# A change to a kernel

A Trainium2 kernel in Tile for eight cores. Each change is traced through the code before it is run; then its result is given, and at the end why.

## The inputs

From the reference program:

~~~python
kernel_name = 'mk_perceiver_d1_seqx_r4_b5b664'
~~~

The reference program's inputs, by name, type and shape, before any split over the cores:

~~~text
x: bfloat16 [64, 64, 256]
ctx_768: bfloat16 [64, 256, 192]
L0_xattn_Wq: bfloat16 [256, 512]
L0_xattn_Wk: bfloat16 [192, 512]
L0_xattn_Wv: bfloat16 [192, 512]
L0_xattn_Wo: bfloat16 [512, 256]
L0_xattn_bo: bfloat16 [256]
L0_attn_Wq: bfloat16 [256, 256]
L0_attn_bq: bfloat16 [256]
L0_attn_Wk: bfloat16 [256, 256]
L0_attn_bk: bfloat16 [256]
L0_attn_Wv: bfloat16 [256, 256]
L0_attn_bv: bfloat16 [256]
L0_attn_Wo: bfloat16 [256, 256]
L0_attn_bo: bfloat16 [256]
L0_attn_rw: bfloat16 [16, 16, 64]
L0_ffn_router_w: bfloat16 [256, 8]
L0_ffn_w_in: bfloat16 [8, 256, 256]
L0_ffn_b_in: bfloat16 [8, 256]
L0_ffn_w_out: bfloat16 [8, 256, 256]
L0_ffn_b_out: bfloat16 [8, 256]
~~~

## The kernel

This version passes the check below. Parts that the changes do not touch are left out, as marked.

~~~python
import concourse.bass as bass
import concourse.tile as tile
from concourse import libnrt, mybir
F32 = mybir.dt.float32
BF16 = mybir.dt.bfloat16
ALU = mybir.AluOpType
ACTF = mybir.ActivationFunctionType
AX = mybir.AxisListType
ET = mybir.EngineType
_CORES = ("core_a", "core_b", "hbm")
NT = 4
BIG = -3.0e38
def input_shard_spec():
    return {"x": (_CORES, None, None), "ctx_768": (_CORES, None, None)}
ARRIVAL = {("ctx", 0): 2650, "wk": 4200, ("x", 0): 4100, "wv": 5200, "wq": 6000, ("ctx", 1): 6600, ("x", 1): 7000,
           ("ctx", 2): 8200, ("ctx", 3): 8200, "bo": 8400, "wo": 9200, "bo2": 9400, "rw": 9600, "lb": 9800, "lWk": 10200,
           "lWq": 10600, "lWv": 11000, "bv": 11200, "lWo": 11600, "rt": 11800, "bout": 12000, ("win", 0): 13600, "bin": 14400,
           ("wout", 0): 16000, ("win", 1): 17600, ("wout", 1): 19200}
CH = {"q": (0, 8000), "c": (0, 3000, 12000, 15000), "a": (0, 3000, 12000, 15000), "l": (0, 12000), "r": (0, 12000), "e": (0, 12000)}
class Bank:
    def __init__(self, dt=F32, tag="m"):
        self.dt, self.tag, self.t = dt, tag, None
class Step:
    def __init__(self, opts, r, w, alloc, free, chain):
        self.opts, self.r, self.w, self.alloc, self.free, self.chain = opts, r, w, alloc, free, chain
        self.deps, self.users, self.end, self.rank = set(), [], None, 0.0
class Plan:
    BANKS = {"m": 7, "y": 1}
    LAT = 110.0
    def __init__(self):
        self.steps, self.writers, self.at = [], {}, {}
    def add(self, opts, r=(), w=(), alloc=(), free=(), chain=0.0):
        s = Step(opts, r, w, alloc, free, chain)
        for k in r:
            s.deps.update(self.writers.get(k, ()))
        for k in w:
            self.writers.setdefault(k, []).append(s)
        for d in s.deps:
            d.users.append(s)
        self.steps.append(s)
        return s
    def order(self):
        for s in reversed(self.steps):
            dur = min(o[0] for o in s.opts.values())
            s.rank = dur + max((u.rank + self.LAT for u in s.users), default=0.0)
        free_at = {}
        banks = {k: [0.0] * n for k, n in self.BANKS.items()}
        left, done, out = list(self.steps), set(), []
        while left:
            best = None
            for s in left:
# ... lines 52 to 62 left out
                for eng, (dur, fn) in s.opts.items():
                    start = max(ready, free_at.get(eng, 0.0))
                    key = (start, s.chain - s.rank) if len(s.opts) == 1 else (start, s.chain - s.rank + 1e-3 * dur)
                    if best is None or key < best[0]:
                        best = (key, s, eng, dur, fn, start)
            key, s, eng, dur, fn, start = best
            s.end = start + dur
            free_at[eng] = s.end
            for b in s.alloc:
                av = banks[b.tag]
# ... lines 73 to 79 left out
def kernel(tc, ins, outs):
    nc = tc.nc
    out = outs[0]
    V, S, G, P, D = nc.vector, nc.scalar, nc.gpsimd, nc.tensor, nc.sync
# ... lines 84 to 88 left out
    ):
        def bcast(nm):
            bc[nm] = cst.tile([128, 256], BF16, name="bc_" + nm)
            D.dma_start(out=bc[nm][:], in_=ins[nm][:].unsqueeze(0).to_broadcast([128, 256]))
        def load_lw(nm):
            lw[nm] = cst.tile([128, 2, 256], BF16, name="l" + nm)
            D.dma_start(out=lw[nm][:], in_=ins["L0_attn_" + nm][:, :].rearrange("(k p) e -> p k e", p=128))
        bc, lw = {}, {}
        ctx = cst.tile([128, 8, 2, 192], BF16, name="ctx")
        ctxv = ins["ctx_768"][:, :, :].rearrange("b (p u) c -> p b u c", u=2)
        x_sb = cst.tile([128, NT, 256], BF16, name="x_sb")
        xv = ins["x"][:, :, :].rearrange("(t b) i d -> (b i) t d", t=NT)
        wk_sb = cst.tile([128, 2, 512], BF16, name="wk_sb")
        wv_sb = cst.tile([128, 2, 512], BF16, name="wv_sb")
        wq_sb = cst.tile([128, 2, 512], BF16, name="wq_sb")
# ... lines 104 to 114 left out
        wo_sb = cst.tile([128, 4, 256], BF16, name="wo_sb")
        D.dma_start(out=wo_sb[:], in_=ins["L0_xattn_Wo"][:, :].rearrange("(k p) e -> p k e", p=128))
        bcast("L0_attn_bo")
        rw_sb = cst.tile([128, 2, 64], BF16, name="rw_sb")
        D.dma_start(out=rw_sb[:], in_=ins["L0_attn_rw"][:, :, :].rearrange("(m h) d f -> (h d) m f", m=2))
        lb = cst.tile([128, 2, 2], BF16, name="lb")
        for i, nm in enumerate(("bq", "bk")):
# ... lines 122 to 127 left out
        rt_sb = cst.tile([128, 2, 8], BF16, name="rt_sb")
        D.dma_start(out=rt_sb[:], in_=ins["L0_ffn_router_w"][:, :].rearrange("(k p) e -> p k e", p=128))
        bout = cst.tile([8, 256], BF16, name="bout")
        D.dma_start(out=bout[:], in_=ins["L0_ffn_b_out"][:, :])
        win = cst.tile([128, 8, 2, 256], BF16, name="win")
        wout = cst.tile([128, 8, 2, 256], BF16, name="wout")
        bin_b = cst.tile([128, 8, 2], BF16, name="bin_b")
# ... lines 135 to 139 left out
        ident = cst.tile([128, 128], BF16, name="ident")
        mhalf = cst.tile([128, NT], F32, name="mhalf")
        v_sb = cst.tile([128, 16, 8, 65], BF16, name="v_sb")
        vext = [cst.tile([128, 16, 17], BF16, name=f"vext{t}") for t in range(NT)]
        kvbd = [cst.tile([128, 2, 8, 34], BF16, name=f"kvbd{t}") for t in range(NT)]
        m8 = [(cst.tile([128, 8], F32, name=f"m8_{t}"), cst.tile([128, 14], F32, name=f"lgx{t}")) for t in range(NT)]
        sel = cst.tile([8, 8, 128], BF16, name="sel")
        par = cst.tile([128, 2], F32, name="par")
        rwbd = cst.tile([128, 2, 128], BF16, name="rwbd")
        lbf = cst.tile([128, 2, 2], F32, name="lbf")
        binf = cst.tile([128, 8, 2], F32, name="binf")
        ctxT = cst.tile([128, NT, 2, 512], BF16, name="ctxT")
        kT = cst.tile([128, NT, 4, 512], BF16, name="kT")
        xnT = kp_.tile([128, 2, 512], BF16, name="xnT")
        qT = kp_.tile([128, 4, 512], BF16, name="qT")
        xb = kp_.tile([128, NT, 256], F32, name="xb")
        x1 = kp_.tile([128, NT, 256], F32, name="x1")
        x1b = kp_.tile([128, NT, 256], F32, name="x1b")
        xn2T = kp_.tile([128, 2, 512], BF16, name="xn2T")
        rden = kp_.tile([128, NT, 8], F32, name="rden")
        x2 = kp_.tile([128, NT, 256], F32, name="x2")
        xn3T = kp_.tile([128, 2, 512], BF16, name="xn3T")
        gT = kp_.tile([8, 512], BF16, name="gT")
        osb = [kp_.tile([128, 256], BF16, name=f"osb{t}") for t in range(NT)]
        plan = Plan()
        dma = plan.at
        box = {}
        def tile_of(key, shape, dt=BF16, pool=None, tag=None, bufs=None):
            if key not in box:
                nm = "_".join(str(k) for k in key) if isinstance(key, tuple) else key
                box[key] = (pool or kp_).tile(shape, dt, name=nm, **({"tag": tag, "bufs": bufs} if tag else {}))
            return box[key]
        def claim(b):
            if b.t is None:
                b.t = ps.tile([128, 512 if b.dt is F32 else 1024], b.dt, tag=b.tag, name="bank_" + b.tag, bufs=Plan.BANKS[b.tag])
            return b.t
        def pe(dur, fn, r, w, alloc=(), free=(), chain=0.0):
            plan.add({"PE": (dur, fn)}, r, w, alloc, free, chain)
        def act(cols, fn, r, w, free=(), chain=0.0):
            plan.add({"ACT": (55 + 0.835 * cols, fn)}, r, w, (), free, chain)
        def dve(dur, fn, r, w, free=(), chain=0.0):
            plan.add({"DVE": (dur, fn)}, r, w, (), free, chain)
        def pool(dur, fn, r, w, chain=0.0):
            plan.add({"POOL": (dur, fn)}, r, w, (), (), chain)
        def evac(cols, dst, src, r, w, free=(), chain=0.0, fast=False):
            plan.add({"ACT": (55 + 0.835 * cols, lambda: S.copy(dst(), src())),
                      "DVE": ((cols / (2 if fast else 1) + 62) / 0.96, lambda: V.tensor_copy(dst(), src()))}, r, w, (), free, chain)
        SM = 80.0
        def constants():
# ... lines 189 to 191 left out
            G.affine_select(out=ident[:], in_=ident[:], compare_op=ALU.not_equal, fill=1.0, base=0,
                            pattern=[[-1, 128]], channel_multiplier=1)
            b = Bank()
            for _ in range(8):
                P.matmul(claim(b)[:], warm[:, 0:128], warm[:], start=True, stop=True)
            V.memset(mhalf[:], -0.5)
            V.memset(v_sb[:, :, :, 64:65], 1.0)
            for t in range(NT):
                V.memset(vext[t][:, :, 16:17], 1.0)
                V.memset(m8[t][0][:, 2:8], BIG)
                V.memset(m8[t][1][:, 8:14], BIG)
            for t in range(NT):
                V.memset(kvbd[t][:], 0.0)
            V.memset(sel[:], 0.0)
        def late_constants():
            def seldiag():
                G.affine_select(out=sel[:], in_=sel[:], compare_op=ALU.not_equal, fill=1.0, base=0,
                                pattern=[[-1, 8], [0, 128]], channel_multiplier=1)
            def block_rw():
                idv = ident[:].rearrange("p (a two d) -> p two a d", two=2, d=16)
                for hh in range(2):
                    V.tensor_reduce(out=par[:, hh : hh + 1], in_=idv[:, hh], axis=AX.XY, op=ALU.add)
                    V.tensor_scalar(out=rwbd[:, :, hh * 64 : hh * 64 + 64], in0=rw_sb[:], scalar1=par[:, hh : hh + 1],
                                    scalar2=None, op0=ALU.mult)
            pool(1033, seldiag, (), ["sel"])
            pool(130, lambda: G.tensor_copy(lbf[:], lb[:]), ["lb"], ["lbf"])
            pool(140, lambda: G.tensor_copy(binf[:], bin_b[:]), ["bin"], ["binf"])
            dve(560, block_rw, ["rw"], ["rwbd"])
        def layernorm(src, n, keys_in, keys_out, ch, nm):
            mv = lambda: tile_of((nm, "mv"), [128, n, 2], F32)
            rs = lambda: tile_of((nm, "rs"), [128, n], F32)
            def stats(i):
                st = tile_of((nm, "st", i), [128, 6], F32)
                V.bn_stats(out=st[:], in_=src(i))
                V.bn_aggr(out=mv()[:, i, :], in_=st[:])
            def apply(i):
                V.tensor_scalar(out=tile_of((nm, i), [128, 256])[:], in0=src(i), scalar1=mv()[:, i, 0:1],
                                scalar2=rs()[:, i : i + 1], op0=ALU.subtract, op1=ALU.mult)
            for i in range(n):
                dve(480, lambda i=i: stats(i), [keys_in[i]], [(nm, "mv")], chain=ch)
            dve(SM, lambda: V.tensor_scalar(out=rs()[:], in0=mv()[:, :, 1], scalar1=1e-5, scalar2=None, op0=ALU.add),
                [(nm, "mv")], [(nm, "var")], chain=ch)
            pool(340 + 165 * n, lambda: G.tensor_tensor(out=rs()[:], in0=rs()[:], in1=mhalf[:, 0:n], op=ALU.pow),
                 [(nm, "var")], [(nm, "rs")], chain=ch)
            for i in range(n):
                dve(256, lambda i=i: apply(i), [(nm, "rs")], [keys_out[i]], chain=ch)
        def turn(dst, src, key_in, key_out, ch):
            b = Bank(BF16)
            def go():
                for k in range(2):
                    P.transpose(claim(b)[:, k * 128 : k * 128 + 128], src()[:, k * 128 : k * 128 + 128], ident[:])
            pe(132, go, [key_in], [b], [b], chain=ch)
            evac(256, dst, lambda: b.t[:, 0:256].rearrange("p (k c) -> p k c", k=2), [b], [key_out], [b], ch, fast=True)
        def context(t, ch):
            b = Bank(BF16)
            def turns():
                for ab in range(2):
                    for u in range(4):
                        P.transpose(claim(b)[:, ab * 512 + u * 128 : ab * 512 + u * 128 + 128],
                                    ctx[:, 2 * t + u // 2, u % 2, ab * 64 : ab * 64 + 128], ident[:])
# ... lines 252 to 255 left out
            A, B = lambda: ctxT[:, t, 0, :], lambda: ctxT[:, t, 1, :]
            def keys(g, be, bo):
                pe_, po_ = claim(be), claim(bo)
                ce, co = slice(256 * g, 256 * g + 128), slice(256 * g + 128, 256 * g + 256)
                P.matmul(pe_[:], wk_sb[:, 0, ce], A(), start=True, stop=False)
                P.matmul(po_[:], wk_sb[:, 1, co], B(), start=True, stop=False)
                P.matmul(pe_[:], wk_sb[64:128, 1, ce], B()[64:128], start=False, stop=True)
                P.matmul(po_[:], wk_sb[0:64, 0, co], A()[0:64], start=False, stop=True)
            def values(g, be, bo):
                pe_, po_ = claim(be), claim(bo)
                je, jo = slice(256 * g, 256 * g + 128), slice(256 * g + 128, 256 * g + 256)
                P.matmul(pe_[:], A()[:, je], wv_sb[:, 0, :], start=True, stop=False)
                P.matmul(po_[:], B()[:, jo], wv_sb[:, 1, :], start=True, stop=False)
                P.matmul(pe_[:], B()[64:128, je], wv_sb[64:128, 1, :], start=False, stop=True)
                P.matmul(po_[:], A()[0:64, jo], wv_sb[0:64, 0, :], start=False, stop=True)
            for g in range(2):
                bk = [Bank(), Bank()]
                pe(800, lambda g=g, bk=bk: keys(g, *bk), [("ctxT", t), "wk"], bk, bk, chain=ch)
                for i in range(2):
                    evac(512, lambda g=g, i=i: kT[:, t, 2 * g + i, :], lambda i=i, bk=bk: bk[i].t[:], [bk[i]], [("kT", t)], [bk[i]], ch)
            for g in range(2):
                bv = [Bank(), Bank()]
                pe(800, lambda g=g, bv=bv: values(g, *bv), [("ctxT", t), "wv"], bv, bv, chain=ch)
                for i in range(2):
                    evac(512, lambda g=g, i=i: v_sb[:, 4 * t + 2 * g + i, :, 0:64],
                         lambda i=i, bv=bv: bv[i].t[:].rearrange("p (h d) -> p h d", h=8), [bv[i]], [("v", t)], [bv[i]], ch)
        def queries(hf, ch):
            hs = slice(256 * hf, 256 * hf + 256)
            layernorm(lambda i: x_sb[:, 2 * hf + i, :], 2, [("x", hf)] * 2, [("xn", 2 * hf + i) for i in range(2)], ch, f"ln1_{hf}")
            for i in range(2):
                c = hf * 256 + i * 128
                turn(lambda c=c: xnT[:, :, c : c + 128], lambda i=i: box[f"ln1_{hf}", i], ("xn", 2 * hf + i), ("xnT", hf), ch)
            def project(g, b):
                for pr in range(2):
                    for k in range(2):
                        e0 = (2 * g + pr) * 128
                        P.matmul(claim(b)[:, pr * 256 : pr * 256 + 256], wq_sb[:, k, e0 : e0 + 128], xnT[:, k, hs], start=(k == 0), stop=(k == 1))
            for g in range(2):
                b = Bank()
                pe(524, lambda g=g, b=b: project(g, b), [("xnT", hf), "wq"], [b], [b], chain=ch)
                evac(512, lambda g=g: qT[:, 2 * g : 2 * g + 2, hs], lambda b=b: b.t[:].rearrange("p (r c) -> p r c", r=2), [b], [("qT", hf)], [b], ch)
            for i in range(2):
                t = 2 * hf + i
                pool(623, lambda t=t: G.tensor_tensor(out=xb[:, t, :], in0=x_sb[:, t, :], in1=bc["L0_xattn_bo"][:], op=ALU.add),
                     [("x", hf), "bo"], [("xb", t)], ch)
        def xattn(t, ch):
            P_ = lambda bb: tile_of(("p", t, bb), [128, 2, 2, 4, 64])
            def scores(bb, sp):
                tok = slice(t * 128 + bb * 64, t * 128 + bb * 64 + 64)
                for u in range(2):
                    j0 = bb * 256 + u * 128
                    for pr in range(4):
                        for hh in range(2):
                            r = slice(hh * 64, hh * 64 + 64)
                            c0 = (u * 4 + pr) * 64
                            P.matmul(claim(sp[hh])[:, c0 : c0 + 64], kT[r, t, pr, j0 : j0 + 128], qT[r, pr, tok],
                                     start=True, stop=True, skip_group_check=True)
            for bb in range(2):
                sp = [Bank(), Bank()]
                pe(300, lambda bb=bb, sp=sp: scores(bb, sp), [("kT", t), ("qT", t // 2)], sp, sp, chain=ch)
                for hh in range(2):
                    act(512, lambda bb=bb, hh=hh, sp=sp: S.activation(P_(bb)[:, hh].rearrange("p u r i -> p (u r i)"), sp[hh].t[:], ACTF.Exp, scale=0.125),
                        [sp[hh]], [("p", t)], [sp[hh]], ch)
            o_sb = lambda: tile_of(("o", t), [128, 8, 64])
            def weighted(g, b):
                ov = claim(b)[:, 0:260].rearrange("p (h e) -> p h e", h=4)
                for h4 in range(4):
                    h = 4 * g + h4
                    for u in range(2):
                        for bb in range(2):
                            P.matmul(ov[bb * 64 : bb * 64 + 64, h4, :], P_(bb)[:, h % 2, u, h // 2, :],
                                     v_sb[:, 4 * t + 2 * bb + u, h, :], start=(u == 0), stop=(u == 1), skip_group_check=True)
            def normalise(g, b):
                ov = b.t[:, 0:260].rearrange("p (h e) -> p h e", h=4)
                rd = rden[:, t, 4 * g : 4 * g + 4]
                V.reciprocal(rd, ov[:, :, 64])
                V.tensor_tensor(out=o_sb()[:, 4 * g : 4 * g + 4, :], in0=ov[:, :, 0:64],
                                in1=rd.unsqueeze(2).to_broadcast([128, 4, 64]), op=ALU.mult)
            for g in range(2):
                b = Bank()
                pe(430, lambda g=g, b=b: weighted(g, b), [("p", t), ("v", t)], [b], [b], chain=ch)
                dve(480, lambda g=g, b=b: normalise(g, b), [b], [("o", t)], [b], ch)
            bt, by = Bank(BF16), Bank()
            oT = lambda: tile_of(("oT", t), [128, 4, 128])
            def turns():
                for k in range(4):
                    P.transpose(claim(bt)[:, k * 128 : k * 128 + 128], o_sb()[:, 2 * k : 2 * k + 2, :].rearrange("p h d -> p (h d)"), ident[:])
            def project():
                for k in range(4):
                    P.matmul(claim(by)[:, 0:256], oT()[:, k, :], wo_sb[:, k, :], start=(k == 0), stop=(k == 3))
# ... lines 346 to 352 left out
        def linear(hf, ch):
            hs = slice(hf * 256, hf * 256 + 256)
            kp = lambda: tile_of(("kp", hf), [128, 4, 2, 2, 128])
            qp = lambda: tile_of(("qp", hf), [128, 4, 2, 256])
            A_ = lambda nm: tile_of((nm, hf), [128, 2, 256])
            def project(nm, b):
                for m in range(2):
                    for k in range(2):
                        P.matmul(claim(b)[:, m * 256 : m * 256 + 256], lw[nm][:, k, m * 128 : m * 128 + 128], xn2T[:, k, hs],
                                 start=(k == 0), stop=(k == 1))
            for i, nm in ((1, "Wk"), (0, "Wq")):
                b = Bank()
                pe(524, lambda nm=nm, b=b: project(nm, b), [("xn2T", hf), "l" + nm], [b], [b], chain=ch)
                for m in range(2):
                    plan.add({"ACT": (270, lambda nm=nm, b=b, m=m, i=i: S.activation(A_(nm)[:, m, :], b.t[:, m * 256 : m * 256 + 256], ACTF.Identity, bias=lbf[:, i, m : m + 1])),
                              "DVE": (335, lambda nm=nm, b=b, m=m, i=i: V.tensor_scalar(out=A_(nm)[:, m, :], in0=b.t[:, m * 256 : m * 256 + 256], scalar1=lbf[:, i, m : m + 1], scalar2=None, op0=ALU.add))},
                             [b, "lbf"], [(nm, hf)], (), [b] if m else (), ch)
            def relu(dst, b):
                V.tensor_scalar(out=dst, in0=b.t[:], scalar1=0.0, scalar2=1e-6, op0=ALU.max, op1=ALU.add)
            def kfeat(kb):
                for tt in range(2):
                    for m in range(2):
                        for r in range(4):
                            rs = slice(32 * r, 32 * r + 32)
                            c0 = (tt * 2 + m) * 128
                            P.matmul(claim(kb[r])[:, c0 : c0 + 128], A_("Wk")[rs, m, tt * 128 : tt * 128 + 128], rwbd[rs, m, :],
                                     start=True, stop=True, tile_position=(32 * r, 0))
            def qfeat(qb):
                for m in range(2):
                    for r in range(4):
                        rs = slice(32 * r, 32 * r + 32)
                        P.matmul(claim(qb[r])[:, m * 256 : m * 256 + 256], rwbd[rs, m, :], A_("Wq")[rs, m, :],
                                 start=True, stop=True, tile_position=(32 * r, 0))
            kb = [Bank() for _ in range(4)]
            pe(480, lambda: kfeat(kb), [("Wk", hf), "rwbd"], kb, kb, chain=ch)
            for r in range(4):
                dve(598, lambda r=r: relu(kp()[:, r].rearrange("p t m f -> p (t m f)"), kb[r]), [kb[r]], [("kp", hf)], [kb[r]], ch)
            def values(t, b):
                for k in range(2):
                    P.matmul(claim(b)[:, 0:256], xn2T[:, k, t * 128 : t * 128 + 128], lw["Wv"][:, k, :], start=(k == 0), stop=(k == 1))
# ... lines 393 to 400 left out
            pe(400, lambda: qfeat(qb), [("Wq", hf), "rwbd"], qb, qb, chain=ch)
            for r in range(4):
                dve(598, lambda r=r: relu(qp()[:, r].rearrange("p m f -> p (m f)"), qb[r]), [qb[r]], [("qp", hf)], [qb[r]], ch)
            def kvsum(t, bk):
                for pr in range(8):
                    for bb in range(2):
                        r = slice(bb * 64, bb * 64 + 64)
                        P.matmul(claim(bk[bb])[:, pr * 34 : pr * 34 + 34], kp()[r, pr % 4, t % 2, pr // 4, :],
                                 vext[t][r, 2 * pr : 2 * pr + 2, :].rearrange("p h d -> p (h d)"), start=True, stop=True)
            def reads(t, bn):
                for pr in range(8):
                    for bb in range(2):
                        c = (t % 2) * 128 + bb * 64
                        P.matmul(claim(bn)[bb * 64 : bb * 64 + 64, pr * 34 : pr * 34 + 34], qp()[:, pr % 4, pr // 4, c : c + 64],
                                 kvbd[t][:, bb, pr, :], start=True, stop=True)
            def normalise(t, bn):
                nv = bn.t[:, 0:272].rearrange("p (h e) -> p h e", h=16)
                rn = tile_of(("rn", t), [128, 16], F32)
                V.tensor_scalar(out=rn[:], in0=nv[:, :, 16], scalar1=1e-6, scalar2=None, op0=ALU.add)
                V.reciprocal(rn[:], rn[:])
                V.tensor_tensor(out=tile_of(("o2", t), [128, 16, 16])[:], in0=nv[:, :, 0:16],
                                in1=rn[:].unsqueeze(2).to_broadcast([128, 16, 16]), op=ALU.mult)
            def project2(t, by):
                for k in range(2):
                    P.matmul(claim(by)[:, 0:256], box["o2T", t][:, k, :], lw["Wo"][:, k, :], start=(k == 0), stop=(k == 1))
            for tt in range(2):
                t = 2 * hf + tt
                bk, bn, by = [Bank(), Bank()], Bank(), Bank()
                pe(260, lambda t=t, bk=bk: kvsum(t, bk), [("kp", hf), ("vext", t)], bk, bk, chain=ch)
# ... lines 430 to 435 left out
                pe(430, lambda t=t, bn=bn: reads(t, bn), [("qp", hf), ("kvbd", t)], [bn], [bn], chain=ch)
# ... lines 437 to 442 left out
        def router(hf, ch):
            T = lambda nm, shape, dt=F32: tile_of((nm, hf), [128, 2] + shape, dt)
            b, bt = Bank(), Bank(BF16)
            def logits(tt):
                tsl = slice((2 * hf + tt) * 128, (2 * hf + tt) * 128 + 128)
                for k in range(2):
                    P.matmul(claim(b)[:, tt * 8 : tt * 8 + 8], xn3T[:, k, tsl], rt_sb[:, k, :], start=(k == 0), stop=(k == 1))
            def best(tt):
                top, lgx = m8[2 * hf + tt]
                mx, z, rep = T("mx", [8]), T("z", [8]), T("rep", [14])
                V.tensor_copy(lgx[:, 0:8], b.t[:, tt * 8 : tt * 8 + 8])
                V.max(out=mx[:, tt, :], in_=lgx[:, 0:8])
                V.tensor_scalar(out=z[:, tt, :], in0=lgx[:, 0:8], scalar1=mx[:, tt, 0:1], scalar2=None, op0=ALU.subtract)
                V.tensor_copy(top[:, 0:2], mx[:, tt, 0:2])
                V.match_replace(out=rep[:, tt, :], in_to_replace=top[:], in_values=lgx[:], imm_value=BIG)
            def gates():
                th, z, pr, sm, rep = T("th", [8]), T("z", [8]), T("pr", [8]), T("sm", []), T("rep", [14])
                V.tensor_scalar(out=z[:], in0=th[:], scalar1=-1.0, scalar2=1.0, op0=ALU.mult, op1=ALU.add)
                V.reciprocal(z[:], z[:])
                V.scalar_tensor_tensor(out=pr[:], in0=th[:], scalar=1.0, in1=z[:], op0=ALU.add, op1=ALU.mult)
                V.tensor_reduce(out=sm[:], in_=pr[:], axis=AX.X, op=ALU.add)
                V.reciprocal(sm[:], sm[:])
                V.scalar_tensor_tensor(out=pr[:], in0=rep[:, :, 0:8], scalar=BIG, in1=pr[:], op0=ALU.is_equal, op1=ALU.mult)
                V.tensor_tensor(out=T("gb", [8], BF16)[:], in0=pr[:], in1=sm[:].unsqueeze(2).to_broadcast([128, 2, 8]), op=ALU.mult)
            def turns():
                for tt in range(2):
                    P.transpose(claim(bt)[0:8, tt * 128 : tt * 128 + 128], T("gb", [8], BF16)[:, tt, :], ident[:])
            for tt in range(2):
                pe(70, lambda tt=tt: logits(tt), [("xn3T", 2 * hf + tt), "rt"], [(b, tt)], [b] if tt == 0 else (), chain=ch)
                dve(500, lambda tt=tt: best(tt), [(b, tt)], [("z", hf)], [b] if tt else (), ch)
            act(16, lambda: S.activation(T("th", [8])[:], T("z", [8])[:], ACTF.Tanh, scale=0.5), [("z", hf)], [("th", hf)], chain=ch)
            dve(900, gates, [("th", hf)], [("gb", hf)], chain=ch)
            pe(132, turns, [("gb", hf)], [bt], [bt], chain=ch)
            dve(200, lambda: V.tensor_copy(gT[:, hf * 256 : hf * 256 + 256], bt.t[0:8, 0:256]), [bt], [("gT", hf)], [bt], ch)
        def experts(hf, ch):
            hs = slice(hf * 256, hf * 256 + 256)
            by = Bank(tag="y")
            H = lambda e: tile_of(("h", hf, e), [128, 2, 256], pool=wk, tag="h", bufs=4)
            HG = lambda e: tile_of(("hg", hf, e), [128, 2, 256], pool=wk, tag="hg", bufs=4)
            def bias():
                for tt in range(2):
                    P.matmul(claim(by)[:, tt * 256 : tt * 256 + 256], gT[:, hf * 256 + tt * 128 : hf * 256 + tt * 128 + 128], bout[:],
                             start=(tt == 0), stop=False, skip_group_check=True)
            def hidden(e, b):
                for m in range(2):
                    for k in range(2):
                        P.matmul(claim(b)[:, m * 256 : m * 256 + 256], win[:, e, k, m * 128 : m * 128 + 128], xn3T[:, k, hs], start=(k == 0), stop=(k == 1))
            def spread(e, b):
                P.matmul(claim(b)[:, 0:256], sel[:, e, :], gT[:, hs], start=True, stop=True)
            def gate(e, b):
                V.tensor_tensor(out=HG(e)[:], in0=H(e)[:], in1=b.t[:, 0:256].unsqueeze(1).to_broadcast([128, 2, 256]), op=ALU.mult)
            def project(e, tt):
                for k in range(2):
                    P.matmul(claim(by)[:, tt * 256 : tt * 256 + 256], HG(e)[:, k, tt * 128 : tt * 128 + 128], wout[:, e, k, :],
                             start=False, stop=(e == 7 and k == 1), skip_group_check=True)
            for e in range(8):
                b, bg = Bank(), Bank()
                n = 8 * hf + e
                pe(524, lambda e=e, b=b: hidden(e, b), [("xn3T", 2 * hf), ("xn3T", 2 * hf + 1), ("win", e // 4)], [b], [b], chain=ch)
                for m in range(2):
                    act(256, lambda e=e, b=b, m=m: S.activation(H(e)[:, m, :], b.t[:, m * 256 : m * 256 + 256], ACTF.Gelu_apprx_tanh, bias=binf[:, e, m : m + 1]),
                        [b, "binf", ("hg", n - 4), "exps"], [("h", n)], [b] if m else (), ch)
                pe(131, lambda e=e, bg=bg: spread(e, bg), [("gT", hf), "sel"], [bg], [bg], chain=ch)
                dve(598, lambda e=e, bg=bg: gate(e, bg), [bg, ("h", n), ("y", n - 4)], [("hg", n)], [bg], ch)
                if e == 0:
                    pe(262, bias, [("gT", hf), "bout"], [("y0", hf)], [by], chain=ch)
                for tt in range(2):
                    pe(262, lambda e=e, tt=tt: project(e, tt), [("hg", n), ("y0", hf), ("wout", e // 4)], [("y", n), ("ye", hf, tt)], chain=ch)
            for tt in range(2):
                t = 2 * hf + tt
                dve(335, lambda t=t, tt=tt: V.tensor_tensor(out=osb[t][:], in0=x2[:, t, :], in1=by.t[:, tt * 256 : tt * 256 + 256], op=ALU.add),
                    [("ye", hf, tt), ("x2", t)], [("osb", t)], [by] if tt else (), ch)
        for key, at in ARRIVAL.items():
            dma[key] = at
        late_constants()
        for hf in range(2):
# ... lines 519 to 523 left out
        for hf in range(2):
# ... lines 525 to 527 left out
        for hf in range(2):
# ... lines 529 to 533 left out
        gath = kp_.tile([128, NT, 7, 256], BF16, name="gath")
# ... lines 535 to 556 left out
~~~

## The check

Each version is built for the chip and then run in the instruction-level simulator with its race detector on. The run must end, and the outputs must be finite and agree with the reference within bounds. A version can fail by a data race, a semaphore race, a deadlock, NaN or inf, wrong values, a read of memory that it has not written, or a refusal by the build. The simulator fills memory that was never written with NaN and refuses most reads of bytes that still belong to an earlier tile. Tile gives a tile its slot at its first write; tiles of one tag take their slots in the order in which the code first writes them, while other ready work may be reordered; a deadlock over slots is found when the kernel is built.

## Change 1, to the kernel above

~~~diff
--- before.py
+++ after.py
@@ -21,16 +21,18 @@
     def __init__(self, dt=F32, tag="m"):
         self.dt, self.tag, self.t = dt, tag, None
 class Step:
-    def __init__(self, opts, r, w, alloc, free, chain):
-        self.opts, self.r, self.w, self.alloc, self.free, self.chain = opts, r, w, alloc, free, chain
+    def __init__(self, opts, r, w, alloc, free, chain, mode):
+        self.opts, self.r, self.w, self.alloc, self.free, self.chain, self.mode = opts, r, w, alloc, free, chain, mode
         self.deps, self.users, self.end, self.rank = set(), [], None, 0.0
 class Plan:
     BANKS = {"m": 7, "y": 1}
-    LAT = 110.0
+    LAT = 130.0
+    SWITCH = 109.0
+    SHARED = 350.0
     def __init__(self):
         self.steps, self.writers, self.at = [], {}, {}
-    def add(self, opts, r=(), w=(), alloc=(), free=(), chain=0.0):
-        s = Step(opts, r, w, alloc, free, chain)
+    def add(self, opts, r=(), w=(), alloc=(), free=(), chain=0.0, mode=None):
+        s = Step(opts, r, w, alloc, free, chain, mode)
         for k in r:
             s.deps.update(self.writers.get(k, ()))
         for k in w:
@@ -43,7 +45,7 @@
         for s in reversed(self.steps):
             dur = min(o[0] for o in s.opts.values())
             s.rank = dur + max((u.rank + self.LAT for u in s.users), default=0.0)
-        free_at = {}
+        free_at, mode = {}, "full"
         banks = {k: [0.0] * n for k, n in self.BANKS.items()}
         left, done, out = list(self.steps), set(), []
         while left:
@@ -61,13 +63,17 @@
                 if ready is None:
                     continue
                 for eng, (dur, fn) in s.opts.items():
-                    start = max(ready, free_at.get(eng, 0.0))
-                    key = (start, s.chain - s.rank) if len(s.opts) == 1 else (start, s.chain - s.rank + 1e-3 * dur)
+                    start = max(ready + (self.SHARED if eng == "DVE" and len(s.opts) > 1 else 0.0), free_at.get(eng, 0.0))
+                    if eng == "PE" and s.mode != mode:
+                        start += self.SWITCH
+                    key = (start, s.chain - s.rank)
                     if best is None or key < best[0]:
                         best = (key, s, eng, dur, fn, start)
             key, s, eng, dur, fn, start = best
             s.end = start + dur
             free_at[eng] = s.end
+            if eng == "PE":
+                mode = s.mode
             for b in s.alloc:
                 av = banks[b.tag]
                 av.remove(min(av))
@@ -138,11 +144,12 @@
                 D.dma_start(out=bin_b[:], in_=ins["L0_ffn_b_in"][:, :].rearrange("e (m p) -> p e m", p=128), allow_slow_non_contiguous=True)
             D.dma_start(out=wout[:, 4 * i : 4 * i + 4], in_=ins["L0_ffn_w_out"][4 * i : 4 * i + 4, :, :].rearrange("e (k p) h -> p e k h", p=128))
         ident = cst.tile([128, 128], BF16, name="ident")
-        mhalf = cst.tile([128, NT], F32, name="mhalf")
         v_sb = cst.tile([128, 16, 8, 65], BF16, name="v_sb")
         vext = [cst.tile([128, 16, 17], BF16, name=f"vext{t}") for t in range(NT)]
         kvbd = [cst.tile([128, 2, 8, 34], BF16, name=f"kvbd{t}") for t in range(NT)]
-        m8 = [(cst.tile([128, 8], F32, name=f"m8_{t}"), cst.tile([128, 14], F32, name=f"lgx{t}")) for t in range(NT)]
+        tops = [cst.tile([128, 2, 8], F32, name=f"top{i}") for i in range(2)]
+        lgxs = [cst.tile([128, 2, 14], F32, name=f"lgx{i}") for i in range(2)]
+        epsb = cst.tile([128, 128], BF16, name="epsb")
         sel = cst.tile([8, 8, 128], BF16, name="sel")
         par = cst.tile([128, 2], F32, name="par")
         rwbd = cst.tile([128, 2, 128], BF16, name="rwbd")
@@ -173,8 +180,8 @@
             if b.t is None:
                 b.t = ps.tile([128, 512 if b.dt is F32 else 1024], b.dt, tag=b.tag, name="bank_" + b.tag, bufs=Plan.BANKS[b.tag])
             return b.t
-        def pe(dur, fn, r, w, alloc=(), free=(), chain=0.0):
-            plan.add({"PE": (dur, fn)}, r, w, alloc, free, chain)
+        def pe(dur, fn, r, w, alloc=(), free=(), chain=0.0, mode="full"):
+            plan.add({"PE": (dur, fn)}, r, w, alloc, free, chain, mode)
         def act(cols, fn, r, w, free=(), chain=0.0):
             plan.add({"ACT": (55 + 0.835 * cols, fn)}, r, w, (), free, chain)
         def dve(dur, fn, r, w, free=(), chain=0.0):
@@ -192,17 +199,18 @@
             G.affine_select(out=ident[:], in_=ident[:], compare_op=ALU.not_equal, fill=1.0, base=0,
                             pattern=[[-1, 128]], channel_multiplier=1)
             b = Bank()
-            for _ in range(8):
+            for _ in range(4):
                 P.matmul(claim(b)[:], warm[:, 0:128], warm[:], start=True, stop=True)
-            V.memset(mhalf[:], -0.5)
             V.memset(v_sb[:, :, :, 64:65], 1.0)
             for t in range(NT):
                 V.memset(vext[t][:, :, 16:17], 1.0)
-                V.memset(m8[t][0][:, 2:8], BIG)
-                V.memset(m8[t][1][:, 8:14], BIG)
             for t in range(NT):
                 V.memset(kvbd[t][:], 0.0)
+            for hf in range(2):
+                V.memset(tops[hf][:, :, 2:8], BIG)
+                V.memset(lgxs[hf][:, :, 8:14], BIG)
             V.memset(sel[:], 0.0)
+            V.memset(epsb[:], 1e-6)
         def late_constants():
             def seldiag():
                 G.affine_select(out=sel[:], in_=sel[:], compare_op=ALU.not_equal, fill=1.0, base=0,
@@ -219,22 +227,25 @@
             dve(560, block_rw, ["rw"], ["rwbd"])
         def layernorm(src, n, keys_in, keys_out, ch, nm):
             mv = lambda: tile_of((nm, "mv"), [128, n, 2], F32)
-            rs = lambda: tile_of((nm, "rs"), [128, n], F32)
+            rs = lambda: tile_of((nm, "rs"), [128, 2, n], F32)
             def stats(i):
                 st = tile_of((nm, "st", i), [128, 6], F32)
                 V.bn_stats(out=st[:], in_=src(i))
                 V.bn_aggr(out=mv()[:, i, :], in_=st[:])
+            def scale():
+                rv = rs()
+                G.tensor_scalar(out=rv[:, 0, :], in0=mv()[:, :, 1], scalar1=1e-5, scalar2=-0.5, op0=ALU.add, op1=ALU.pow)
+                G.scalar_tensor_tensor(out=rv[:, 1, :], in0=mv()[:, :, 0], scalar=-1.0, in1=rv[:, 0, :], op0=ALU.mult, op1=ALU.mult)
             def apply(i):
-                V.tensor_scalar(out=tile_of((nm, i), [128, 256])[:], in0=src(i), scalar1=mv()[:, i, 0:1],
-                                scalar2=rs()[:, i : i + 1], op0=ALU.subtract, op1=ALU.mult)
+                V.tensor_scalar(out=tile_of((nm, i), [128, 256])[:], in0=src(i), scalar1=rs()[:, 0, i : i + 1],
+                                scalar2=rs()[:, 1, i : i + 1], op0=ALU.mult, op1=ALU.add)
+            def apply_act(i):
+                S.activation(tile_of((nm, i), [128, 256])[:], src(i), ACTF.Identity, bias=rs()[:, 1, i : i + 1], scale=rs()[:, 0, i : i + 1])
             for i in range(n):
                 dve(480, lambda i=i: stats(i), [keys_in[i]], [(nm, "mv")], chain=ch)
-            dve(SM, lambda: V.tensor_scalar(out=rs()[:], in0=mv()[:, :, 1], scalar1=1e-5, scalar2=None, op0=ALU.add),
-                [(nm, "mv")], [(nm, "var")], chain=ch)
-            pool(340 + 165 * n, lambda: G.tensor_tensor(out=rs()[:], in0=rs()[:], in1=mhalf[:, 0:n], op=ALU.pow),
-                 [(nm, "var")], [(nm, "rs")], chain=ch)
+            pool(450 + 165 * n, scale, [(nm, "mv")], [(nm, "rs")], chain=ch)
             for i in range(n):
-                dve(256, lambda i=i: apply(i), [(nm, "rs")], [keys_out[i]], chain=ch)
+                plan.add({"ACT": (270, lambda i=i: apply_act(i)), "DVE": (256, lambda i=i: apply(i))}, [(nm, "rs")], [keys_out[i]], (), (), ch)
         def turn(dst, src, key_in, key_out, ch):
             b = Bank(BF16)
             def go():
@@ -254,31 +265,35 @@
                 evac(512, lambda ab=ab: ctxT[:, t, ab, :], lambda ab=ab: b.t[:, ab * 512 : ab * 512 + 512], [b], [("ctxT", t)],
                      [b] if ab else (), ch, fast=True)
             A, B = lambda: ctxT[:, t, 0, :], lambda: ctxT[:, t, 1, :]
-            def keys(g, be, bo):
-                pe_, po_ = claim(be), claim(bo)
+            def keys(g, be, bo, low):
                 ce, co = slice(256 * g, 256 * g + 128), slice(256 * g + 128, 256 * g + 256)
-                P.matmul(pe_[:], wk_sb[:, 0, ce], A(), start=True, stop=False)
-                P.matmul(po_[:], wk_sb[:, 1, co], B(), start=True, stop=False)
-                P.matmul(pe_[:], wk_sb[64:128, 1, ce], B()[64:128], start=False, stop=True)
-                P.matmul(po_[:], wk_sb[0:64, 0, co], A()[0:64], start=False, stop=True)
-            def values(g, be, bo):
-                pe_, po_ = claim(be), claim(bo)
+                if low:
+                    P.matmul(be.t[:], wk_sb[64:128, 1, ce], B()[64:128], start=False, stop=True)
+                    P.matmul(bo.t[:], wk_sb[0:64, 0, co], A()[0:64], start=False, stop=True)
+                else:
+                    P.matmul(claim(be)[:], wk_sb[:, 0, ce], A(), start=True, stop=False)
+                    P.matmul(claim(bo)[:], wk_sb[:, 1, co], B(), start=True, stop=False)
+            def values(g, be, bo, low):
                 je, jo = slice(256 * g, 256 * g + 128), slice(256 * g + 128, 256 * g + 256)
-                P.matmul(pe_[:], A()[:, je], wv_sb[:, 0, :], start=True, stop=False)
-                P.matmul(po_[:], B()[:, jo], wv_sb[:, 1, :], start=True, stop=False)
-                P.matmul(pe_[:], B()[64:128, je], wv_sb[64:128, 1, :], start=False, stop=True)
-                P.matmul(po_[:], A()[0:64, jo], wv_sb[0:64, 0, :], start=False, stop=True)
-            for g in range(2):
-                bk = [Bank(), Bank()]
-                pe(800, lambda g=g, bk=bk: keys(g, *bk), [("ctxT", t), "wk"], bk, bk, chain=ch)
-                for i in range(2):
-                    evac(512, lambda g=g, i=i: kT[:, t, 2 * g + i, :], lambda i=i, bk=bk: bk[i].t[:], [bk[i]], [("kT", t)], [bk[i]], ch)
-            for g in range(2):
-                bv = [Bank(), Bank()]
-                pe(800, lambda g=g, bv=bv: values(g, *bv), [("ctxT", t), "wv"], bv, bv, chain=ch)
-                for i in range(2):
-                    evac(512, lambda g=g, i=i: v_sb[:, 4 * t + 2 * g + i, :, 0:64],
-                         lambda i=i, bv=bv: bv[i].t[:].rearrange("p (h d) -> p h d", h=8), [bv[i]], [("v", t)], [bv[i]], ch)
+                if low:
+                    P.matmul(be.t[:], B()[64:128, je], wv_sb[64:128, 1, :], start=False, stop=True)
+                    P.matmul(bo.t[:], A()[0:64, jo], wv_sb[0:64, 0, :], start=False, stop=True)
+                else:
+                    P.matmul(claim(be)[:], A()[:, je], wv_sb[:, 0, :], start=True, stop=False)
+                    P.matmul(claim(bo)[:], B()[:, jo], wv_sb[:, 1, :], start=True, stop=False)
+            for fn, wkey in ((keys, "wk"), (values, "wv")):
+                bks = [[Bank(), Bank()] for _ in range(2)]
+                for g in range(2):
+                    pe(526, lambda g=g, bks=bks, fn=fn: fn(g, *bks[g], False), [("ctxT", t), wkey], [(bks[g][0], "hi")], bks[g], chain=ch)
+                for g in range(2):
+                    pe(263, lambda g=g, bks=bks, fn=fn: fn(g, *bks[g], True), [(bks[g][0], "hi")], bks[g], chain=ch, mode="rows2")
+                    for i in range(2):
+                        bk = bks[g][i]
+                        if fn is keys:
+                            evac(512, lambda g=g, i=i: kT[:, t, 2 * g + i, :], lambda bk=bk: bk.t[:], [bk], [("kT", t)], [bk], ch)
+                        else:
+                            evac(512, lambda g=g, i=i: v_sb[:, 4 * t + 2 * g + i, :, 0:64],
+                                 lambda bk=bk: bk.t[:].rearrange("p (h d) -> p h d", h=8), [bk], [("v", t)], [bk], ch)
         def queries(hf, ch):
             hs = slice(256 * hf, 256 * hf + 256)
             layernorm(lambda i: x_sb[:, 2 * hf + i, :], 2, [("x", hf)] * 2, [("xn", 2 * hf + i) for i in range(2)], ch, f"ln1_{hf}")
@@ -312,7 +327,7 @@
                                      start=True, stop=True, skip_group_check=True)
             for bb in range(2):
                 sp = [Bank(), Bank()]
-                pe(300, lambda bb=bb, sp=sp: scores(bb, sp), [("kT", t), ("qT", t // 2)], sp, sp, chain=ch)
+                pe(264, lambda bb=bb, sp=sp: scores(bb, sp), [("kT", t), ("qT", t // 2)], sp, sp, chain=ch, mode="rows2")
                 for hh in range(2):
                     act(512, lambda bb=bb, hh=hh, sp=sp: S.activation(P_(bb)[:, hh].rearrange("p u r i -> p (u r i)"), sp[hh].t[:], ACTF.Exp, scale=0.125),
                         [sp[hh]], [("p", t)], [sp[hh]], ch)
@@ -333,7 +348,7 @@
                                 in1=rd.unsqueeze(2).to_broadcast([128, 4, 64]), op=ALU.mult)
             for g in range(2):
                 b = Bank()
-                pe(430, lambda g=g, b=b: weighted(g, b), [("p", t), ("v", t)], [b], [b], chain=ch)
+                pe(264, lambda g=g, b=b: weighted(g, b), [("p", t), ("v", t)], [b], [b], chain=ch, mode="cols2")
                 dve(480, lambda g=g, b=b: normalise(g, b), [b], [("o", t)], [b], ch)
             bt, by = Bank(BF16), Bank()
             oT = lambda: tile_of(("oT", t), [128, 4, 128])
@@ -367,8 +382,10 @@
                     plan.add({"ACT": (270, lambda nm=nm, b=b, m=m, i=i: S.activation(A_(nm)[:, m, :], b.t[:, m * 256 : m * 256 + 256], ACTF.Identity, bias=lbf[:, i, m : m + 1])),
                               "DVE": (335, lambda nm=nm, b=b, m=m, i=i: V.tensor_scalar(out=A_(nm)[:, m, :], in0=b.t[:, m * 256 : m * 256 + 256], scalar1=lbf[:, i, m : m + 1], scalar2=None, op0=ALU.add))},
                              [b, "lbf"], [(nm, hf)], (), [b] if m else (), ch)
-            def relu(dst, b):
-                V.tensor_scalar(out=dst, in0=b.t[:], scalar1=0.0, scalar2=1e-6, op0=ALU.max, op1=ALU.add)
+            def relu(dst, b, w):
+                plan.add({"ACT": (482, lambda: S.activation(dst(), b.t[:], ACTF.Relu)),
+                          "DVE": (598, lambda: V.tensor_scalar(out=dst(), in0=b.t[:], scalar1=0.0, scalar2=None, op0=ALU.max))},
+                         [b], [w], (), [b], ch)
             def kfeat(kb):
                 for tt in range(2):
                     for m in range(2):
@@ -384,9 +401,9 @@
                         P.matmul(claim(qb[r])[:, m * 256 : m * 256 + 256], rwbd[rs, m, :], A_("Wq")[rs, m, :],
                                  start=True, stop=True, tile_position=(32 * r, 0))
             kb = [Bank() for _ in range(4)]
-            pe(480, lambda: kfeat(kb), [("Wk", hf), "rwbd"], kb, kb, chain=ch)
+            pe(480, lambda: kfeat(kb), [("Wk", hf), "rwbd"], kb, kb, chain=ch, mode="rows4")
             for r in range(4):
-                dve(598, lambda r=r: relu(kp()[:, r].rearrange("p t m f -> p (t m f)"), kb[r]), [kb[r]], [("kp", hf)], [kb[r]], ch)
+                relu(lambda r=r: kp()[:, r].rearrange("p t m f -> p (t m f)"), kb[r], ("kp", hf))
             def values(t, b):
                 for k in range(2):
                     P.matmul(claim(b)[:, 0:256], xn2T[:, k, t * 128 : t * 128 + 128], lw["Wv"][:, k, :], start=(k == 0), stop=(k == 1))
@@ -398,21 +415,29 @@
                                                          in1=bc["L0_attn_bv"][:].rearrange("p (h d) -> p h d", h=16), op=ALU.add),
                     [b, "bv"], [("vext", t)], [b], ch)
             qb = [Bank() for _ in range(4)]
-            pe(400, lambda: qfeat(qb), [("Wq", hf), "rwbd"], qb, qb, chain=ch)
+            pe(400, lambda: qfeat(qb), [("Wq", hf), "rwbd"], qb, qb, chain=ch, mode="rows4")
             for r in range(4):
-                dve(598, lambda r=r: relu(qp()[:, r].rearrange("p m f -> p (m f)"), qb[r]), [qb[r]], [("qp", hf)], [qb[r]], ch)
+                relu(lambda r=r: qp()[:, r].rearrange("p m f -> p (m f)"), qb[r], ("qp", hf))
             def kvsum(t, bk):
+                for bb in range(2):
+                    r = slice(bb * 64, bb * 64 + 64)
+                    P.matmul(claim(bk[bb])[:, 0:272], epsb[r, :], vext[t][r, :, :].rearrange("p h d -> p (h d)"),
+                             start=True, stop=False, skip_group_check=True)
                 for pr in range(8):
                     for bb in range(2):
                         r = slice(bb * 64, bb * 64 + 64)
                         P.matmul(claim(bk[bb])[:, pr * 34 : pr * 34 + 34], kp()[r, pr % 4, t % 2, pr // 4, :],
-                                 vext[t][r, 2 * pr : 2 * pr + 2, :].rearrange("p h d -> p (h d)"), start=True, stop=True)
+                                 vext[t][r, 2 * pr : 2 * pr + 2, :].rearrange("p h d -> p (h d)"),
+                                 start=False, stop=(pr == 7), skip_group_check=True)
             def reads(t, bn):
+                for bb in range(2):
+                    P.matmul(claim(bn)[bb * 64 : bb * 64 + 64, 0:272], epsb[:, 0:64], kvbd[t][:, bb].rearrange("p r e -> p (r e)"),
+                             start=True, stop=False, skip_group_check=True)
                 for pr in range(8):
                     for bb in range(2):
                         c = (t % 2) * 128 + bb * 64
                         P.matmul(claim(bn)[bb * 64 : bb * 64 + 64, pr * 34 : pr * 34 + 34], qp()[:, pr % 4, pr // 4, c : c + 64],
-                                 kvbd[t][:, bb, pr, :], start=True, stop=True)
+                                 kvbd[t][:, bb, pr, :], start=False, stop=(pr == 7), skip_group_check=True)
             def normalise(t, bn):
                 nv = bn.t[:, 0:272].rearrange("p (h e) -> p h e", h=16)
                 rn = tile_of(("rn", t), [128, 16], F32)
@@ -426,14 +451,14 @@
             for tt in range(2):
                 t = 2 * hf + tt
                 bk, bn, by = [Bank(), Bank()], Bank(), Bank()
-                pe(260, lambda t=t, bk=bk: kvsum(t, bk), [("kp", hf), ("vext", t)], bk, bk, chain=ch)
+                pe(420, lambda t=t, bk=bk: kvsum(t, bk), [("kp", hf), ("vext", t)], bk, bk, chain=ch, mode="rows2")
                 for bb in range(2):
                     for hh in range(2):
                         rs, cs = slice(64 * hh, 64 * hh + 64), slice(17 * hh, 17 * hh + 17)
                         evac(136, lambda t=t, bb=bb, rs=rs, cs=cs: kvbd[t][rs, bb, :, cs],
                              lambda bk=bk, bb=bb, rs=rs, cs=cs: bk[bb].t[:, 0:272].rearrange("p (r e) -> p r e", r=8)[rs, :, cs],
                              [bk[bb]], [("kvbd", t)], [bk[bb]] if hh else (), ch)
-                pe(430, lambda t=t, bn=bn: reads(t, bn), [("qp", hf), ("kvbd", t)], [bn], [bn], chain=ch)
+                pe(420, lambda t=t, bn=bn: reads(t, bn), [("qp", hf), ("kvbd", t)], [bn], [bn], chain=ch, mode="cols2")
                 dve(640, lambda t=t, bn=bn: normalise(t, bn), [bn], [("o2", t)], [bn], ch)
                 turn(lambda t=t: tile_of(("o2T", t), [128, 2, 128])[:], lambda t=t: box["o2", t][:].rearrange("p h d -> p (h d)"), ("o2", t), ("o2T", t), ch)
                 pe(262, lambda t=t, by=by: project2(t, by), [("o2T", t), "lWo"], [by], [by], chain=ch)
@@ -447,14 +472,16 @@
                 tsl = slice((2 * hf + tt) * 128, (2 * hf + tt) * 128 + 128)
                 for k in range(2):
                     P.matmul(claim(b)[:, tt * 8 : tt * 8 + 8], xn3T[:, k, tsl], rt_sb[:, k, :], start=(k == 0), stop=(k == 1))
-            def best(tt):
-                top, lgx = m8[2 * hf + tt]
-                mx, z, rep = T("mx", [8]), T("z", [8]), T("rep", [14])
-                V.tensor_copy(lgx[:, 0:8], b.t[:, tt * 8 : tt * 8 + 8])
-                V.max(out=mx[:, tt, :], in_=lgx[:, 0:8])
-                V.tensor_scalar(out=z[:, tt, :], in0=lgx[:, 0:8], scalar1=mx[:, tt, 0:1], scalar2=None, op0=ALU.subtract)
-                V.tensor_copy(top[:, 0:2], mx[:, tt, 0:2])
-                V.match_replace(out=rep[:, tt, :], in_to_replace=top[:], in_values=lgx[:], imm_value=BIG)
+            lgx, top = lgxs[hf], tops[hf]
+            def best():
+                mx = T("mx", [8])
+                for tt in range(2):
+                    V.max(out=mx[:, tt, :], in_=lgx[:, tt, 0:8])
+                V.tensor_tensor(out=T("z", [8])[:], in0=lgx[:, :, 0:8], in1=mx[:, :, 0:1].to_broadcast([128, 2, 8]), op=ALU.subtract)
+            def mark():
+                V.tensor_copy(top[:, :, 0:2], T("mx", [8])[:, :, 0:2])
+                for tt in range(2):
+                    V.match_replace(out=T("rep", [14])[:, tt, :], in_to_replace=top[:, tt, :], in_values=lgx[:, tt, :], imm_value=BIG)
             def gates():
                 th, z, pr, sm, rep = T("th", [8]), T("z", [8]), T("pr", [8]), T("sm", []), T("rep", [14])
                 V.tensor_scalar(out=z[:], in0=th[:], scalar1=-1.0, scalar2=1.0, op0=ALU.mult, op1=ALU.add)
@@ -468,10 +495,12 @@
                 for tt in range(2):
                     P.transpose(claim(bt)[0:8, tt * 128 : tt * 128 + 128], T("gb", [8], BF16)[:, tt, :], ident[:])
             for tt in range(2):
-                pe(70, lambda tt=tt: logits(tt), [("xn3T", 2 * hf + tt), "rt"], [(b, tt)], [b] if tt == 0 else (), chain=ch)
-                dve(500, lambda tt=tt: best(tt), [(b, tt)], [("z", hf)], [b] if tt else (), ch)
+                pe(70, lambda tt=tt: logits(tt), [("xn3T", 2 * hf + tt), "rt"], [b], [b] if tt == 0 else (), chain=ch)
+            evac(16, lambda: lgx[:, :, 0:8], lambda: b.t[:, 0:16].rearrange("p (t e) -> p t e", t=2), [b], [("lg", hf)], [b], ch)
+            dve(300, best, [("lg", hf)], [("z", hf)], (), ch)
             act(16, lambda: S.activation(T("th", [8])[:], T("z", [8])[:], ACTF.Tanh, scale=0.5), [("z", hf)], [("th", hf)], chain=ch)
-            dve(900, gates, [("th", hf)], [("gb", hf)], chain=ch)
+            dve(300, mark, [("z", hf)], [("rep", hf)], (), ch)
+            dve(800, gates, [("th", hf), ("rep", hf)], [("gb", hf)], chain=ch)
             pe(132, turns, [("gb", hf)], [bt], [bt], chain=ch)
             dve(200, lambda: V.tensor_copy(gT[:, hf * 256 : hf * 256 + 256], bt.t[0:8, 0:256]), [bt], [("gT", hf)], [bt], ch)
         def experts(hf, ch):
~~~

### Trace

1. The hunks in order.
 - `Step`/`Plan.add` gain `mode`. `LAT` goes to 130, and `SWITCH` and `SHARED` are added. `order` adds delays to `start` and tracks `mode`.
 - `mhalf` and `m8` go. `tops`, `lgxs` and `epsb` come.
 - `pe` takes `mode`. `constants` does 4 warm matmuls and memsets the new tiles.
 - `layernorm`: `rs` is [128,2,n], a Pool `scale` makes both columns, and `apply` runs on ACT or DVE.
 - `context`: `keys`/`values` are cut into a full-row part and a half-row part, with banks held across two steps.
 - `scores`, `weighted`: durations and modes only.
 - `relu` runs on ACT or DVE without the 1e-6. `kvsum`/`reads` gain an `epsb` matmul and accumulate.
 - `router`: one evacuation into `lgx`, then `best`, `mark`, `gates`.

2. Scheduler. Could the delays emit a step before its producer? `SHARED` and `SWITCH` only raise `start`, and `s.deps` is unchanged. Every PE step goes through `pe`, whose default "full" equals the initial mode. The dictionaries with several engines carry mode None but never name "PE". The lines that compute `ready` are partly left out. Only the changed start enters `s.end`, so a later step sees a later end. No ordering is lost.

3. New tiles. Who writes `tops[hf][:, :, 2:8]`, `lgxs[hf][:, :, 8:14]` and `epsb` before the first read? The DVE memsets in `constants` do: `V.memset(tops[hf][:, :, 2:8], BIG)`, its `lgxs` twin and `V.memset(epsb[:], 1e-6)`. The call of `constants` is in omitted lines, but the passing version needed the memsets of `v_sb`, `kvbd` and `sel` from the same body. Printed uses of `m8` and `mhalf` are all replaced. Space: `tops` plus `lgxs` is 2·64+2·112=352 B, against 4·(32+56)=352 B before. `epsb` adds 256 B.

4. Layernorm. For n=2, `G.tensor_scalar(... op0=ALU.add, op1=ALU.pow)` gives rv[:,0,:]=(var+1e-5)^-0.5. `G.scalar_tensor_tensor` gives rv[:,1,:]=(mean·-1)·rstd. Then `apply` computes x·rstd − mean·rstd, equal to the old (x−mean)·rstd. All operands are SBUF F32, so Pool touches no PSUM. The second Pool instruction reads what the first wrote; each partition belongs to one core, and Tile tracks the overlap besides. The Trainium skill does not list this Pool instruction by name, so a build refusal stays a small residue. `apply_act` uses Identity with [128,1] scale and bias, which ScalarE takes as per-partition pointer operands. Does the Pool step wait for both stats? Both write key `(nm, "mv")`, so it does.

5. Split keys, g=0 and g=1. The hi step allocates `bks[g]` and writes `claim(be)[:]`, `claim(bo)[:]` with `start=True`. The low step reads key `(bks[g][0], "hi")` and accumulates into `be.t`, `bo.t` with `start=False`. Can another group clear the bits in between? The skill's PSUM page says a first matmul clears only its own 2 KiB bank in the quadrants written. The Bank is freed only by the evacuation, which depends on the low step through key `bk`. Each [128,512] F32 tile is one whole bank, so no other group shares it.

6. Lambda captures: `fn=fn, bks=bks, g=g` are defaults, and the evacuation binds `bk=bk`. `if fn is keys` is decided during the trace. For g=1, i=1: kT chunk 3 against co=384:512, and v block 4t+3 against jo=384:512. Both agree.

7. Slots. Can holding four banks in `keys` deadlock against 7? A holder of hi banks needs only its low step, which allocates nothing, and evacuations, which allocate nothing. So a held pair always drains. With 4 for `kb` the request waits until the plan has four. Tile sees first writes in plan order, and each freeing step is emitted before a reuse is chosen, as far as the printed `av.remove(min(av))` shows.

8. `kvsum`. The first matmul has lhsT `epsb[r, :]` [64,128] and rhs [64,272]: every row gets 1e-6·Σ over 64 tokens of vext. Then pr=0 adds columns 0:34, pr=3 adds 102:136 and pr=7 adds 238:272, using heads 2pr and 2pr+1, i.e. columns 34pr. The sum equals Σ(relu+1e-6)·v. Row tiles 0 and 64 write separate banks, `bk[0]` and `bk[1]`, so no two row tiles meet in one bank. Bits on 0:272 are set by the first, so the rest add.

9. `reads`. `epsb[:, 0:64]` [128,64] times kvbd[t][:,bb] as [128,272] goes to rows bb·64. Does the start for bb=1 clear the bits of bb=0? Rows 64–127 are quadrants 2 and 3, and the page gives the zero region as the quadrants written, so rows 0–63 keep theirs. Off-diagonal kvbd is zero from its memset, so the added term is 1e-6·Σ over that head's features, as before. Stops come only at pr=7, but `skip_group_check=True` is on every matmul of these groups, and Tile orders the later DVE/ACT readers behind the last matmul.

10. `relu`: max(x,0) on ACT Relu or DVE, PSUM to bf16 SBUF. `ch` comes from `linear`, `dst` is called late, and the key is ("kp",hf) or ("qp",hf). The free is on this sole reader.

11. Router. Both logits steps write key `b` and the evacuation reads `b`, so it follows both. Does tt=1's `start=True` harm tt=0? tt=0's pair is complete by then and data is not cleared. Could tt=1 claim first, with no alloc? Equal keys keep tt=0 ahead under `<`; the xn3T times come partly from omitted lines, and the alloc condition is unchanged. `lgx[:, :, 0:8]` takes columns 0:16 as [128,2,8].

12. `best` writes mx per tt, then z=lgx−mx broadcast. `mark` fills top[:, :, 0:2], then match_replace gives rep with BIG at the two best, the six pads absorbing the six BIG entries. `gates` overwrites z and reads `rep`. It depends on ("th",hf), after tanh has read z, and on ("rep",hf). Both are registered earlier in the code, so the dependencies exist.

13. Forecast: no fault was found. The riskiest new access is the accumulation onto the `epsb` product and the banks held between hi and low; it is closed by whole-bank Tile slots and by `[(bks[g][0], "hi")]` feeding the low step, with evacuation behind it. Residual doubt lies in the Pool instruction's acceptance and in the omitted lines. The version is expected to pass.

Verdict before the run: it passes the check (chance of passing: 87 in 100).

### Result

The version was refused by the build.

~~~text
AssertionError: tensor_scalar on nc.gpsimd: op0=add and op1=pow must each be one of bypass, add, subtract, mult, max, min, is_equal, is_gt, is_ge, is_le, is_lt, the Pool engine's TENSOR_SCALAR op set (neuron-cc: NCC_IXCG966 "Instruction engine check failed (Pool)"; a bit-vector op pair is a Vector-engine-only form there, NCC_IBIR766). not_equal and the bit-vector ops run on nc.vector.tensor_scalar; divide, pow, mod and abs_max on neither engine's tensor_scalar
~~~

## Trying a fix

The message refuses the Pool instruction in `scale()`: `G.tensor_scalar` carries `op0=ALU.add, op1=ALU.pow`. `add` is in the Pool set that it lists; `pow` is not, and it says that neither engine's tensor_scalar takes `pow`. The change brought this in by fusing +1e-5 with power -0.5. Before, `add` ran in `V.tensor_scalar` and `pow` in `G.tensor_tensor` against `mhalf`, a form that passed. A repair must supply that form again, with a written -0.5 tile, still in the one Pool step that yields rstd and -mean*rstd. Moving the pair to DVE would meet the same refusal. The next line, `G.scalar_tensor_tensor`, is as unproven on Pool as the refused one; a negation by listed `mult` and a `G.tensor_tensor` product give the same value. No other printed tensor_scalar uses `pow`.

~~~diff
--- before.py
+++ after.py
@@ -145,4 +145,5 @@
             D.dma_start(out=wout[:, 4 * i : 4 * i + 4], in_=ins["L0_ffn_w_out"][4 * i : 4 * i + 4, :, :].rearrange("e (k p) h -> p e k h", p=128))
         ident = cst.tile([128, 128], BF16, name="ident")
+        mhalf = cst.tile([128, NT], F32, name="mhalf")
         v_sb = cst.tile([128, 16, 8, 65], BF16, name="v_sb")
         vext = [cst.tile([128, 16, 17], BF16, name=f"vext{t}") for t in range(NT)]
@@ -202,4 +203,5 @@
             for _ in range(4):
                 P.matmul(claim(b)[:], warm[:, 0:128], warm[:], start=True, stop=True)
+            V.memset(mhalf[:], -0.5)
             V.memset(v_sb[:, :, :, 64:65], 1.0)
             for t in range(NT):
@@ -235,6 +237,8 @@
             def scale():
                 rv = rs()
-                G.tensor_scalar(out=rv[:, 0, :], in0=mv()[:, :, 1], scalar1=1e-5, scalar2=-0.5, op0=ALU.add, op1=ALU.pow)
-                G.scalar_tensor_tensor(out=rv[:, 1, :], in0=mv()[:, :, 0], scalar=-1.0, in1=rv[:, 0, :], op0=ALU.mult, op1=ALU.mult)
+                G.tensor_scalar(out=rv[:, 0, :], in0=mv()[:, :, 1], scalar1=1e-5, scalar2=None, op0=ALU.add)
+                G.tensor_tensor(out=rv[:, 0, :], in0=rv[:, 0, :], in1=mhalf[:, 0:n], op=ALU.pow)
+                G.tensor_scalar(out=rv[:, 1, :], in0=mv()[:, :, 0], scalar1=-1.0, scalar2=None, op0=ALU.mult)
+                G.tensor_tensor(out=rv[:, 1, :], in0=rv[:, 1, :], in1=rv[:, 0, :], op=ALU.mult)
             def apply(i):
                 V.tensor_scalar(out=tile_of((nm, i), [128, 256])[:], in0=src(i), scalar1=rs()[:, 0, i : i + 1],
~~~

Both Pool tensor_scalar calls now hold only listed operations, and `pow` is back in the tensor_tensor form of the passing version. `mhalf` costs 16 bytes of data per partition and is written by the DVE memset before any layernorm step; Tile orders the in-place chain. The new risk is small. A second fault hidden by the early refusal, in the split banks, the `epsb` sums or the router, weighs more, though the trace found none there. Chance of passing: 87 in 100.

The patched version passed the check.

The run confirms the cause and, for the check, cures the fault; the patched version was not run on a chip. The replacement of `G.scalar_tensor_tensor` was not tested alone, so whether the old line builds stays open. The patch gives up the two-instruction `scale`, now four. "A repair must supply that form again" is too strong: a `Sqrt` activation and `V.reciprocal` are another route. That the `mhalf` memset precedes layernorm rests on the left-out call of `constants`.

## Why change 1 failed

The deciding rule is the build's: on Pool, each op of a `tensor_scalar` has to belong to the set listed in the message, whatever the schedule or the data. Before the change the `add` ran on the Vector engine, and the power was taken by a Pool `tensor_tensor`, whose exponent came from a tile. The message does not say whether the `G.scalar_tensor_tensor` would have been refused next.

On a chip. The build refuses this version, so no program exists and nothing reaches a chip.

The trace in hindsight. Step 4 went wrong. It worked out the value of the fused instruction and checked memory and dtype, but never asked whether the op pair is legal there. It let the doubt shrink to "a small residue". The removed lines gave the sign: a constant tile and its memset, which a scalar -0.5 would have saved, and a separate instruction for the `add`. That detour called for a question. The exact op set comes from the message.

Step 13 kept the Pool instruction as residual doubt, yet ranked the `epsb` accumulation and the held banks as riskiest; the patched version kept both and passed. Step 3 rightly found no printed use of `mhalf` left, but did not ask why the tile had existed. Its space sums recount correctly: 352 B against 352 B, plus 256 B for `epsb`.

To carry over. When a change moves an op to another instruction or engine, or folds two instructions into one, check each op against the set that this engine accepts for that instruction, here `pow` in a Pool `tensor_scalar`. A removed constant tile such as `mhalf` that fed the op as a tensor is a sign that the scalar form may not exist.
